# A change to a kernel

A Trainium2 kernel in raw Bass. Each change is traced through the code before it is run; then its result is given, and at the end why.

## The inputs

From the reference program:

~~~python
kernel_name = 'mk_xattn_ffn_d2_seqx_r8_2d5807'
~~~

The reference program's inputs, by name, type and shape:

~~~text
x: float32 [32, 128, 128]
ctx_1024: float32 [32, 128, 128]
L0_xattn_Wq: float32 [128, 128]
L0_xattn_Wk: float32 [128, 128]
L0_xattn_Wv: float32 [128, 128]
L0_xattn_Wo: float32 [128, 128]
L0_ffn_Wg: float32 [128, 8]
L0_ffn_bg: float32 [8]
L0_ffn_W1: float32 [8, 128, 256]
L0_ffn_b1: float32 [8, 256]
L0_ffn_W2: float32 [8, 256, 128]
L0_ffn_b2: float32 [8, 128]
L1_xattn_q_w: float32 [128, 128]
L1_xattn_q_b: float32 [128]
L1_xattn_k_w: float32 [128, 128]
L1_xattn_k_b: float32 [128]
L1_xattn_v_w: float32 [128, 128]
L1_xattn_v_b: float32 [128]
L1_xattn_o_w: float32 [128, 128]
L1_xattn_o_b: float32 [128]
L1_ffn_W1: float32 [512, 128]
L1_ffn_b1: float32 [512]
L1_ffn_W2: float32 [128, 512]
L1_ffn_b2: float32 [128]
~~~

## The kernel

This version passes the check below. Parts that the changes do not touch are left out, as marked.

~~~python
from contextlib import ExitStack
import concourse.bass as bass
from concourse import mybir
F32 = mybir.dt.float32
BF16 = mybir.dt.bfloat16
U32 = mybir.dt.uint32
U16 = mybir.dt.uint16
ACT = mybir.ActivationFunctionType
ALU = mybir.AluOpType
AX = mybir.AxisListType
B, S, D = 32, 128, 128
H = 16
DH = D // H
E = 8
HID = 256
NCH = HID // 128
G = 4
NG = B // G
F = 512
FC = F // 128
WINDOW = 64
EPS = 1e-5
QB = 127.0
MAGIC = 1.5 * 2.0 ** 23
SLOT = 64
ROWS = 6 * DH
Q_L, K_L = 4, 3
# ... lines 28 to 66 left out
def build(nc, t, out):
    ctx = ExitStack()
    with ctx:
        def sb(name, shape, dt=F32):
            return ctx.enter_context(nc.sbuf_tensor(name, shape, dt))
        def ps(name, shape, dt=F32):
            return ctx.enter_context(nc.psum_tensor(name, shape, dt))
        def sem(name):
            return ctx.enter_context(nc.semaphore(name))
        X = sb("X", [128, B, D])
        ctxT = sb("ctxT", [128, B, S])
        ident = sb("ident", [128, 128])
        identb = sb("identb", [128, 128], BF16)
        rope_c = [sb(f"rope_c{i}", [128, 2, DH]) for i in range(2)]
        rope_s = [sb(f"rope_s{i}", [128, 2, DH]) for i in range(2)]
        pick = sb("pick", [128, H, 128], BF16)
        mask = sb("mask", [128, 2, 128], BF16)
        iota = sb("iota", [128, E])
        ones = sb("ones", [1, 128])
        wq = [sb(f"wq{i}", [128, D]) for i in range(2)]
        wkv = [sb(f"wkv{i}", [128, 2 * D]) for i in range(2)]
        wo = [sb(f"wo{i}", [128, D]) for i in range(2)]
        qkvb = sb("qkvb", [1, 3 * D])
        ob = sb("ob", [1, D])
        wg = sb("wg", [128, E])
        bg = sb("bg", [1, E])
        w1 = sb("w1", [128, E, HID])
        b1 = sb("b1", [128, E, NCH])
        w2 = sb("w2", [128, E, NCH, D])
        b2 = sb("b2", [E, D])
# ... lines 97 to 122 left out
        QT = [sb(f"QT{i}", [128, H // 2, 128], BF16) for i in range(2)]
        KT = [sb(f"KT{i}", [128, H // 2, 128], BF16) for i in range(2)]
        V = [sb(f"V{i}", [128, H, 32]) for i in range(4)]
# ... lines 126 to 128 left out
        PT = [sb(f"PT{i}", [128, H // 2, 128]) for i in range(2)]
# ... lines 130 to 132 left out
        onT = sb("onT", [128, 128])
        xg = sb("xg", [128, G, D])
        xgT = [sb(f"xgT{i}", [128, G, 128]) for i in range(2)]
        logit = sb("logit", [128, G, E])
        top = sb("top", [128, G, 8])
        topi = sb("topi", [128, G, 8], U32)
        topf = sb("topf", [128, G, 8])
# ... lines 140 to 148 left out
        combT = [sb(f"combT{i}", [E, G, 128]) for i in range(2)]
        hid = [[sb(f"hid{i}{c}", [128, G, 128]) for c in range(NCH)] for i in range(2)]
# ... lines 151 to 166 left out
        M = [ps(f"M{i}", [128, 512]) for i in range(4)]
        Mb = [m[:, :].bitcast(BF16) for m in M]
        loaded_first = sem("loaded_first")
        loaded_x = sem("loaded_x")
        loaded = sem("loaded")
        consts_pool = sem("consts_pool")
        wabs_ready = sem("wabs_ready")
        wsum_ps = sem("wsum_ps")
        wstep = sem("wstep")
        w_ternary = sem("w_ternary")
        out_done = [sem(f"out_done{i}") for i in range(2)]
        LOADS_FIRST, LOADS_X, LOADS = 16 * 9, 16 * 3, 16 * 20
        stats_ready = [sem(f"stats_ready{i}") for i in range(4)]
        ln_step = [sem(f"ln_step{i}") for i in range(4)]
        ln_ready = [sem(f"ln_ready{i}") for i in range(4)]
        LN_STEPS = 7
        CONSTS = 13
        WARM_UP = 16
        layers = [AttentionEvents(sem, L) for L in range(2)]
        m_xg = sem("m_xg")
        m_xgT_ps = sem("m_xgT_ps")
        m_xgT_sb = sem("m_xgT_sb")
        m_logit_ps = sem("m_logit_ps")
        m_logit_sb = sem("m_logit_sb")
        m_top = sem("m_top")
        m_carry = sem("m_carry")
# ... lines 193 to 201 left out
        m_y_added = sem("m_y_added")
        GATE_STEPS = 9
# ... lines 204 to 223 left out
        def after(eng, s, v):
            if not isinstance(v, int) or v > 0:
                eng.wait_ge(s, v)
        def one(tensor, n):
            return tensor[:, bass.ds(n, 1)].rearrange("p a b -> p (a b)")
        def pipeline(eng, L, step):
            FIRST, LAST, LOOP0, TURNS = -5, B, 3, (5, 6)[L]
            def peeled(n):
                step(n, n % 4, lambda k: 0 <= n + k < B)
            for n in range(FIRST, LOOP0):
                peeled(n)
            if eng is nc.tensor:
                keep_warm(layers[L])
            with eng.Fori(LOOP0, LOOP0 + 4 * (TURNS - 1) + 1, 4) as n:
                for i in range(4):
                    step(n + i, (LOOP0 + i) % 4, lambda k: True)
            for n in range(LOOP0 + 4 * TURNS, LAST + 1):
                peeled(n)
# ... lines 242 to 258 left out
        def _(sp):
            def load(counter, *pairs):
                for dst, src in pairs:
                    sp.dma_start(dst, src).then_inc(counter, 16)
            load(loaded_first, (X[:, 0:4, :], t["x"][:, 0:4, :]), (ident[:, :], t["c_ident"]),
                 (ctxT[:, 0:4, :], t["ctxT"][:, 0:4, :]), (wq[0][:, :], t["wq0"]), (wkv[0][:, :], t["wkv0"]),
                 (rope_c[0][:, :, :], t["c_rope_c0"]), (rope_s[0][:, :, :], t["c_rope_s0"]),
                 (identb[:, :].bitcast(U16), t["c_identb"]), (pick[:, :, :].bitcast(U16), t["c_pick"]))
            load(loaded_x, (X[:, 4:, :], t["x"][:, 4:, :]), (ctxT[:, 4:, :], t["ctxT"][:, 4:, :]),
                 (wo[0][:, :], t["wo0"]))
            load(loaded, (mask[:, 0, :].bitcast(U16), t["c_mask_qk"]), (mask[:, 1, :].bitcast(U16), t["c_mask_kq"]),
                 (rope_c[1][:, :, :], t["c_rope_c1"]), (rope_s[1][:, :, :], t["c_rope_s1"]),
                 (iota[:, :], t["c_iota"]), (wq[1][:, :], t["wq1"]), (wkv[1][:, :], t["wkv1"]),
                 (wo[1][:, :], t["wo1"]), (qkvb[:, :], t["qkvb"]), (ob[:, :], t["ob"]), (wg[:, :], t["wg"]),
                 (bg[:, :], t["bg"]), (w1[:, :, :], t["w1"]), (b1[:, :, :], t["b1"]), (w2[:, :, :, :], t["w2"]),
                 (b2[:, :], t["b2"]), (fw1[:, :], t["fw1"]), (fw2[:, :, :], t["fw2"]),
                 (fb1[:, :], t["fb1"].broadcast_to([128, F])), (fb2[:, :], t["fb2"].broadcast_to([128, D])))
            with sp.Fori(0, B - 1, 2) as n:
                for p in range(2):
                    sp.wait_ge(f_out, n + (p + 1))
                    sp.dma_start(out[:, bass.ds(n + p, 1), :].rearrange("p a b -> p (a b)"),
                                 yout[p][:, :]).then_inc(out_done[p], 16)
            for p in range(2):
                sp.wait_ge(out_done[p], 16 * (B // 2))
        @block.gpsimd
        def _(pool):
            pool.memset(minus_half[:, :], -0.5).then_inc(consts_pool, 1)
            pool.memset(half[:, :], 0.5).then_inc(consts_pool, 1)
            for i in range(2):
                pool.memset(stack[i][:, :, :], 0.0).then_inc(consts_pool, 1)
            for i in range(4):
                pool.memset(V[i][:, :, :], 1.0).then_inc(consts_pool, 1)
            pool.memset(msplit[:, :], 0.0).then_inc(consts_pool, 1)
            pool.memset(ones[:, :], 1.0).then_inc(consts_pool, 1)
            pool.memset(onesq[:, :], 1.0).then_inc(consts_pool, 1)
            pool.memset(absmax[:, :, :], 1.0).then_inc(consts_pool, 1)
            pool.memset(magic[:, :], MAGIC).then_inc(consts_pool, 1)
            pool.wait_ge(consts_pool, CONSTS)
            pool.wait_ge(loaded, LOADS)
            def moments(k, j):
                base = j * LN_STEPS
                at = bass.ds(j * 2, 2)
                pool.wait_ge(stats_ready[k], j * 2 + 2)
                after(pool, ln_ready[k], j * 2)
                if k > 1 and isinstance(j, int) and j == 0:
                    pool.wait_ge(ln_ready[k - 2], B)
                ln_m, ln_d, ln_q, ln_d2, ln_q2, ln_d3, ln_v = ln_tmp[k % 2]
                pool.tensor_tensor(ln_m[:, :], stats[:, at, 1], stats[:, at, 4], ALU.add).then_inc(ln_step[k], 1)
                pool.tensor_tensor(ln_d[:, :], stats[:, at, 1], stats[:, at, 4], ALU.subtract).then_inc(ln_step[k], 1)
                pool.tensor_tensor(ln_q[:, :], stats[:, at, 2], stats[:, at, 5], ALU.add).then_inc(ln_step[k], 1)
                pool.wait_ge(ln_step[k], base + 3)
                pool.tensor_tensor(mean[:, at], ln_m[:, :], half[:, 0:2], ALU.mult).then_inc(ln_ready[k], 1)
                pool.tensor_scalar(ln_d2[:, :], ln_d[:, :], 0.5, None, ALU.mult).then_inc(ln_step[k], 1)
                pool.tensor_scalar(ln_q2[:, :], ln_q[:, :], 1.0 / D, EPS, ALU.mult, ALU.add).then_inc(ln_step[k], 1)
                pool.wait_ge(ln_step[k], base + 5)
                pool.tensor_tensor(ln_d3[:, :], ln_d2[:, :], ln_d2[:, :], ALU.mult).then_inc(ln_step[k], 1)
                pool.wait_ge(ln_step[k], base + 6)
                pool.tensor_tensor(ln_v[:, :], ln_d3[:, :], ln_q2[:, :], ALU.add).then_inc(ln_step[k], 1)
                pool.wait_ge(ln_step[k], base + 7)
                pool.tensor_tensor(rstd[:, at], ln_v[:, :], minus_half[:, 0:2], ALU.pow).then_inc(ln_ready[k], 1)
            def context(a, n, p):
                after(pool, a.proj_ps, n - 1)
                pool.tensor_copy(ctx_now[p][:, :], one(ctxT, n)).then_inc(a.ctx_ready, 1)
            def contexts(a, n):
                context(a, n, 0)
                context(a, n + 1, 1)
            a = layers[0]
            pool.wait_ge(loaded_first, LOADS_FIRST)
            contexts(a, 0)
            moments(0, 0)
            moments(0, 1)
            contexts(a, 2)
            pool.wait_ge(loaded_x, LOADS_X)
            moments(0, 2)
            contexts(a, 4)
            moments(0, 3)
            contexts(a, 6)
            moments(0, 4)
            moments(1, 0)
            with pool.Fori(1, B // 2 - 4) as j:
                moments(0, j + 4)
                contexts(a, j * 2 + 6)
                moments(1, j)
# ... lines 342 to 368 left out
        def _(pe):
            def turn_xn(a, k, p):
                pe.wait_ge(a.xn_ready, k + 1)
                after(pe, a.v_copied, k)
                pe.transpose(M[0][:, 0:128], xn[p % 2][:, :], ident[:, :]).then_inc(a.xnT_ps, 1)
            def project(a, L, k, p):
                pe.wait_ge(a.ctx_ready, k + 1)
                pe.wait_ge(a.xnT_sb, k + 1)
                if L == 1:
                    pe.matmul(M[0][:, 128:512], ones[0:1, :], qkvb[0:1, :], start=True, stop=False,
                              skip_group_check=True)
                pe.matmul(M[0][:, 128:256], xnT[p % 2][:, :], wq[L][:, :], start=(L == 0), stop=True,
                          skip_group_check=True)
                pe.matmul(M[0][:, 256:512], ctx_now[p % 2][:, :], wkv[L][:, :], start=(L == 0), stop=True,
                          skip_group_check=True).then_inc(a.proj_ps, 1)
            def turn_q(a, k, p):
                pe.wait_ge(a.l_ready, k + 1)
                after(pe, a.kT_sb, k)
                for j in range(H // 2):
                    mm = pe.transpose(Mb[1][:, j * 128:(j + 1) * 128],
                                      stack[p % 2][:, 2 * j:2 * j + 2, :].rearrange("p a b -> p (a b)"),
                                      identb[:, :])
                mm.then_inc(a.qT_ps, 1)
            def turn_k(a, k, p):
                pe.wait_ge(a.qT_sb, k + 1)
# ... lines 394 to 416 left out
            def turn_max(a, k):
                pe.wait_ge(a.ms_ready, k + 1)
                after(pe, a.oT_sb, k)
                pe.transpose(Mb[2][:, 0:128], msplit[:, :], identb[:, :]).then_inc(a.mT_ps, 1)
            def scores_turned(a, L, k, p, u):
                pe.wait_ge((a.max0, a.max1)[u], k + 1)
                if u == 0:
                    pe.wait_ge(a.mT_sb, k + 1)
                masked(L, 1, pairs[u])
                for i in range(4):
                    for b in range(2):
                        r, j = 64 * b, 4 * u + i
                        pe.matmul(pairs[u][:, b, i, :], KT[p % 2][r:r + ROWS, j, :], QT[p % 2][r:r + ROWS, j, :],
                                  start=(L == 0), stop=False, skip_group_check=True)
                        mm = pe.matmul(pairs[u][:, b, i, :], pick[r:r + 64, 2 * j + b, :], mT[r:r + 64, :],
                                       start=False, stop=True, skip_group_check=True)
                mm.then_inc((a.st0_ps, a.st1_ps)[u], 1)
            def weighted(a, k, p, u):
# ... lines 435 to 444 left out
                if u == 1:
                    mm.then_inc(a.pv1, 1)
            def turn_o(a, k):
                pe.wait_ge(a.oT_sb, k + 1)
                after(pe, a.x_done, k)
                for j in range(4):
                    mm = pe.transpose(M[3][:, j * 128:(j + 1) * 128], oT[:, j, :], ident[:, :])
                mm.then_inc(a.o_ps, 1)
            def turn_on(a, k):
                pe.wait_ge(a.on_ready, k + 1)
                pe.transpose(M[3][:, 0:128], on[:, :], ident[:, :]).then_inc(a.onT_ps, 1)
            def project_out(a, L, k):
                pe.wait_ge(a.onT_sb, k + 1)
                if L == 1:
                    pe.matmul(M[3][:, 128:256], ones[0:1, :], ob[0:1, :], start=True, stop=False,
                              skip_group_check=True)
                pe.matmul(M[3][:, 128:256], onT[:, :], wo[L][:, :], start=(L == 0), stop=True,
                          skip_group_check=True).then_inc(a.y_ps, 1)
            def attention(L):
                a = layers[L]
                def step(n, p, there):
                    if there(0):
                        scores_turned(a, L, n, p, 0)
                        scores_turned(a, L, n, p, 1)
                    if there(2):
                        turn_q(a, n + 2, p + 2)
                    if there(1):
                        scores(a, L, n + 1, p + 1, 0)
                    if there(4):
                        turn_xn(a, n + 4, p + 4)
                    if there(-1):
                        turn_on(a, n - 1)
                    if there(0):
                        weighted(a, n, p, 0)
                    if there(1):
                        scores(a, L, n + 1, p + 1, 1)
                    if there(0):
                        weighted(a, n, p, 1)
                    if there(2):
                        turn_k(a, n + 2, p + 2)
                    if there(-1):
                        project_out(a, L, n - 1)
                    if there(4):
                        project(a, L, n + 4, p + 4)
                    if there(1):
                        turn_max(a, n + 1)
                    if there(0):
                        turn_o(a, n)
                if L == 0:
                    pe.wait_ge(loaded_x, LOADS_X)
                pipeline(pe, L, step)
            def moe_front(g, p):
                pe.wait_ge(m_xg, (g + 1) * G)
                after(pe, m_xgT_sb, g)
                for b in range(G):
                    mm = pe.transpose(M[0][:, b * 128:(b + 1) * 128], xg[:, b, :], ident[:, :])
                mm.then_inc(m_xgT_ps, 1)
                pe.wait_ge(m_xgT_sb, g + 1)
                after(pe, m_combT_sb, g)
                for b in range(G):
                    pe.matmul(M[1][:, b * E:(b + 1) * E], ones[0:1, :], bg[0:1, :], start=True, stop=False,
                              skip_group_check=True)
                    mm = pe.matmul(M[1][:, b * E:(b + 1) * E], xgT[p][:, b, :], wg[:, :], start=False, stop=True,
                                   skip_group_check=True)
                mm.then_inc(m_logit_ps, 1)
            def moe_comb(g, p):
                pe.wait_ge(m_comb, g + 1)
                for b in range(G):
                    mm = pe.transpose(M[1][0:E, b * 128:(b + 1) * 128], comb[p][:, b, :], ident[:, :])
                mm.then_inc(m_combT_ps, 1)
            def moe_hidden(g, p, e):
                for c in range(NCH):
                    k = e * NCH + c
                    bank = pairs[e % 2][:, c, :, :]
                    after(pe, m_h_sb, g * (E * NCH) + (k - 2 * NCH + 1))
                    pe.matmul(bank, w1[:, e, c * 128:(c + 1) * 128], xgT[p][:, :, :], start=True,
                              stop=True).then_inc(m_h_ps, 1)
            def moe_out(g, e):
                j = e + 1
                after(pe, m_y_added, g * ((E + 1) * G) + (j - 1) * G)
                pe.wait_ge(m_h_sb, g * (E * NCH) + (e + 1) * NCH)
                for b in range(G):
                    for c in range(NCH):
                        mm = pe.matmul(M[2 + j % 2][:, b * 128:(b + 1) * 128], hid[e % 2][c][:, b, :],
                                       w2[:, e, c, :], start=(c == 0), stop=(c == NCH - 1), skip_group_check=True)
                mm.then_inc(m_y_ps, 1)
            def moe_bias(g, p):
                pe.wait_ge(m_combT_sb, g + 1)
                after(pe, m_y_added, g * ((E + 1) * G))
                for b in range(G):
                    mm = pe.matmul(M[2][:, b * 128:(b + 1) * 128], combT[p][:, b, :], b2[:, :], start=True,
                                   stop=True, skip_group_check=True)
                mm.then_inc(m_y_ps, 1)
            def moe():
                def step(g, p, front=True):
                    moe_bias(g, p)
                    moe_hidden(g, p, 0)
                    for e in range(1, E):
                        moe_hidden(g, p, e)
                        moe_out(g, e - 1)
                        if front and e == 2:
                            moe_front(g + 1, 1 - p)
                        if front and e == 5:
                            moe_comb(g + 1, 1 - p)
                    moe_out(g, E - 1)
                moe_front(0, 0)
                moe_comb(0, 0)
                step(0, 0)
                pe.wait_ge(wabs_ready, 2)
                pe.wait_ge(m_combT_sb, 2)
                pe.matmul(M[1][:, 0:2], onesq[:, :], wsum[:, :], start=True, stop=True).then_inc(wsum_ps, 1)
                pe.wait_ge(wstep, 1)
                with pe.Fori(1, NG - 2, 2) as g:
                    step(g, 1)
                    step(g + 1, 0)
                step(NG - 1, 1, front=False)
# ... lines 561 to 567 left out
            def ffn_down(n):
# ... lines 569 to 575 left out
                for c in range(FC):
                    mm = pe.matmul(M[3][:, 0:128], hqT[:, c, :], fw2q[:, c, :], start=(c == 0), stop=(c == FC - 1))
                mm.then_inc(f_y_ps, 1)
            def ffn():
                def step(n, p, there):
                    if there(-1):
                        ffn_down(n - 1)
                    if there(2):
                        ffn_up(n + 2)
                ffn_pipeline(pe, step)
            pe.wait_ge(loaded_first, LOADS_FIRST)
            pe.wait_ge(consts_pool, CONSTS)
            attention(0)
            pe.wait_ge(loaded, LOADS)
            moe()
            attention(1)
            pe.wait_ge(w_ternary, 2)
            ffn()
        @block.scalar
        def _(act):
# ... lines 596 to 630 left out
            def attention(L):
                a = layers[L]
                def step(n, p, there):
                    if there(3):
                        v_out(a, n + 3, p + 3)
                    if there(0):
                        exps(a, n, 0)
                        exps(a, n, 1)
                    if there(2):
                        qT_out(a, n + 2, p + 2)
                    if there(3):
                        high_parts(a, n + 3, p + 3)
                    if there(4):
                        xnT_out(a, n + 4, p + 4)
                    if there(-1):
                        onT_out(a, n - 1)
                    if there(0):
                        oT_out(a, n)
                    if there(2):
                        kT_out(a, n + 2, p + 2)
                pipeline(act, L, step)
            def moe_front(g, p):
                act.wait_ge(m_xgT_ps, g + 1)
                act.copy(xgT[p][:, :, :], M[0][:, :].rearrange("p (b q) -> p b q", b=G)).then_inc(m_xgT_sb, 1)
            def moe_gate(g):
                act.wait_ge(m_gate, g * GATE_STEPS + 1)
                act.activation(egap[:, :], gap[:, :], ACT.Exp).then_inc(m_egap, 1)
            def moe_combT(g, p):
                act.wait_ge(m_combT_ps, g + 1)
                act.copy(combT[p][:, :, :], M[1][0:E, :].rearrange("p (b q) -> p b q", b=G)).then_inc(m_combT_sb, 1)
            def moe_relu(g, e):
                for c in range(NCH):
                    act.wait_ge(m_h_ps, g * (E * NCH) + (e * NCH + c + 1))
                    after(act, m_y_ps, g * (E + 1) + e)
                    act.activation(hid[e % 2][c][:, :, :], pairs[e % 2][:, c, :, :], ACT.Relu,
                                   bias=b1[:, e, c:c + 1]).then_inc(m_h_sb, 1)
            def moe():
                def step(g, p, front=True):
                    moe_relu(g, 0)
                    for e in range(1, E):
                        moe_relu(g, e)
                        if front and e == 2:
                            moe_front(g + 1, 1 - p)
                            moe_gate(g + 1)
                        if front and e == 5:
                            moe_combT(g + 1, 1 - p)
                moe_front(0, 0)
                moe_gate(0)
                moe_combT(0, 0)
                step(0, 0)
                with act.Fori(1, NG - 2, 2) as g:
                    step(g, 1)
                    step(g + 1, 0)
                step(NG - 1, 1, front=False)
# ... lines 685 to 699 left out
            def ffn():
                def step(n, p, there):
                    if there(-1):
                        ffn_turned_h(n - 1)
                    if there(1):
                        ffn_gelu(n + 1, 1 - p)
                    if there(0):
                        ffn_round(n, p)
                    if there(2):
                        ffn_turned_x(n + 2)
                ffn_pipeline(act, step)
# ... lines 711 to 717 left out
        def _(dve):
# ... lines 719 to 781 left out
            O = M[3][:, :].rearrange("p (h d) -> p h d", h=H)
# ... lines 783 to 793 left out
            def first_stats(k):
                dve.bn_stats(one(stats, k), one(X, k)).then_inc(stats_ready[0], 1)
            def next_stats(a, ln, k):
                dve.wait_ge(a.x_done, k + 1)
                dve.bn_stats(one(stats, k), one(X, k)).then_inc(stats_ready[ln], 1)
            def attention(L):
                a = layers[L]
                def step(n, p, there):
                    if there(2):
                        rest(a, n + 2, p + 2)
                    if there(3):
                        rotate(a, L, n + 3)
                    if there(2):
                        middle_parts(a, n + 2, p + 2)
                    if there(-1):
                        denominators(a, n - 1)
                    if there(2):
                        low_parts(a, n + 2, p + 2)
                    if there(3):
                        rotated(a, n + 3)
                    if there(-1):
                        divide(a, n - 1)
                    if there(1):
                        maxima(a, n + 1, 0)
                        maxima(a, n + 1, 1)
                        max_high(a, n + 1)
                    if there(5):
                        normalise(a, L, n + 5, p + 5)
                    if there(1):
                        max_low(a, n + 1)
                    if there(-1):
                        residual(a, n - 1)
                    if there(1):
                        mT_out(a, n + 1)
                    if there(-1):
                        next_stats(a, 2 * L + 1, n - 1)
                    if L == 0 and there(9):
                        if isinstance(n, int) and n == -5:
                            dve.wait_ge(loaded_x, LOADS_X)
                        first_stats(n + 9)
                pipeline(dve, L, step)
            def moe_front(g, p):
                dve.wait_ge(ln_ready[1], g * G + G)
                after(dve, m_xgT_ps, g)
                for b in range(G):
                    normalised(xg[:, b, :], g * G + b).then_inc(m_xg, 1)
            def moe_gate(g, p):
                base = g * GATE_STEPS
                k = [0]
                def step(ins):
                    k[0] += 1
                    ins.then_inc(m_gate, 1)
                dve.wait_ge(m_logit_ps, g + 1)
                dve.tensor_copy(logit[:, :, :], M[1][:, 0:G * E].rearrange("p (b e) -> p b e", b=G)
                                ).then_inc(m_logit_sb, 1)
                dve.wait_ge(m_logit_sb, g + 1)
                after(dve, m_carry, 2 * g)
                dve.memset(carry[:, 0:1], 0.0).then_inc(m_carry, 1)
                for b in range(G):
                    dve.max(top[:, b, :], logit[:, b, :]).then_inc(m_top, 1)
                dve.wait_ge(m_top, (g + 1) * G)
                after(dve, m_carry, 2 * g)
                dve.memset(carry[:, 1:2], 0.0).then_inc(m_carry, 1)
                for b in range(G):
                    dve.max_index(topi[:, b, :], top[:, b, :], logit[:, b, :]).then_inc(m_topi, 1)
                after(dve, m_egap, g)
                step(dve.tensor_tensor(gap[:, :], top[:, :, 1], top[:, :, 0], ALU.subtract))
                dve.wait_ge(m_topi, (g + 1) * G)
                step(dve.tensor_copy(topf[:, :, :], topi[:, :, :]))
                dve.wait_ge(m_egap, g + 1)
                step(dve.tensor_scalar(egap1[:, :], egap[:, :], 1.0, None, ALU.add))
                dve.wait_ge(m_gate, base + 3)
                step(dve.reciprocal(w_first[:, :], egap1[:, :]))
                wide = iota[:, :].unsqueeze(1).broadcast_to([128, G, E])
                step(dve.tensor_tensor(pick1[:, :, :], wide, topf[:, :, 0:1].broadcast_to([128, G, E]), ALU.is_equal))
                step(dve.tensor_tensor(pick2[:, :, :], wide, topf[:, :, 1:2].broadcast_to([128, G, E]), ALU.is_equal))
                dve.wait_ge(m_gate, base + 6)
                step(dve.tensor_tensor(w_second[:, :], egap[:, :], w_first[:, :], ALU.mult))
                step(dve.tensor_tensor(pick1[:, :, :], pick1[:, :, :],
                                       w_first[:, :].unsqueeze(2).broadcast_to([128, G, E]), ALU.mult))
                dve.wait_ge(m_gate, base + 8)
                step(dve.tensor_tensor(pick2[:, :, :], pick2[:, :, :],
                                       w_second[:, :].unsqueeze(2).broadcast_to([128, G, E]), ALU.mult))
                assert k[0] == GATE_STEPS
                dve.wait_ge(m_gate, base + 9)
                dve.tensor_tensor(comb[p][:, :, :], pick1[:, :, :], pick2[:, :, :], ALU.add).then_inc(m_comb, 1)
            def moe_add(g, p, j):
                base = g * ((E + 1) * G)
                dve.wait_ge(m_y_ps, g * (E + 1) + (j + 1))
                for b in range(G):
                    after(dve, m_y_added, base + ((j - 1) * G + b + 1) if j > 0 else 0)
                    if j > 0:
                        dve.wait_ge(m_comb, g + 1)
                    Y = M[2 + j % 2][:, b * 128:(b + 1) * 128]
                    x = one(X, g * G + b)
                    if j == 0:
                        dve.tensor_tensor(x, Y, x, ALU.add).then_inc(m_y_added, 1)
                    else:
                        dve.scalar_tensor_tensor(x, Y, comb[p][:, b, j - 1:j], x, ALU.mult,
                                                 ALU.add).then_inc(m_y_added, 1)
            def moe_stats(g):
                dve.wait_ge(m_y_added, (g + 1) * ((E + 1) * G))
                for b in range(G):
                    dve.bn_stats(one(stats, g * G + b), one(X, g * G + b)).then_inc(stats_ready[2], 1)
            def moe():
                def step(g, p, front=True):
                    moe_add(g, p, 0)
                    for e in range(1, E):
                        moe_add(g, p, e)
                        if front and e == 1:
                            moe_front(g + 1, 1 - p)
                        if front and e == 2:
                            moe_gate(g + 1, 1 - p)
                    moe_add(g, p, E)
                    moe_stats(g)
                moe_front(0, 0)
                moe_gate(0, 0)
                step(0, 0)
                ternary_weights()
                with dve.Fori(1, NG - 2, 2) as g:
                    step(g, 1)
                    step(g + 1, 0)
                step(NG - 1, 1, front=False)
# ... lines 917 to 920 left out
            def ffn_x_max(n, p):
                dve.wait_ge(f_xn, n + 1)
                dve.tensor_reduce(absmax[:, p, 0:1], fxn[:, :], AX.X, ALU.max,
                                  apply_absolute_value=True).then_inc(f_x_max, 1)
            def ffn_h_max(n, p):
                dve.wait_ge(f_gelu, n + 1)
                dve.tensor_reduce(absmax[:, p, 1:2], hact[p][:, :], AX.X, ALU.max,
                                  apply_absolute_value=True).then_inc(f_h_max, 1)
            def ffn_scales(n, p, there, between):
                if there(2):
                    dve.wait_ge(f_x_max, n + 3)
                if there(0):
                    dve.wait_ge(f_h_max, n + 1)
                dve.tensor_scalar(unit[:, p, :], absmax[:, p, :], EPS, 1.0 / QB, ALU.max, ALU.mult).then_inc(f_unit, 1)
                between()
                dve.wait_ge(f_unit, n + 3)
                dve.reciprocal(inverse[:, p, :], unit[:, p, :]).then_inc(f_inverse, 1)
                dve.tensor_tensor(outscale[:, p, :], unit[:, p, :], wscale[:, :], ALU.mult).then_inc(f_outscale, 1)
            def ffn_round_x(n, p):
                dve.wait_ge(f_inverse, n + 1)
                dve.tensor_scalar(fxr[:, :], fxn[:, :], inverse[:, p, 0:1], MAGIC, ALU.mult, ALU.add).then_inc(f_xr, 1)
                dve.wait_ge(f_xr, n + 1)
                after(dve, f_xqT_ps, n)
                dve.tensor_scalar(fxq[:, :], fxr[:, :], MAGIC, QB, ALU.subtract, ALU.min).then_inc(f_xq, 1)
            def ffn_hidden(n, p):
                dve.wait_ge(f_h_ps, n + 1)
                dve.wait_ge(f_outscale, n + 1)
                after(dve, f_gelu, n - 1)
                dve.scalar_tensor_tensor(hpre[p][:, :], M[1][:, :], outscale[:, p, 0:1], fb1[:, :], ALU.mult,
                                         ALU.add).then_inc(f_hpre, 1)
            def ffn_round_h(n):
                dve.wait_ge(f_hr, n + 1)
                after(dve, f_hqT_ps, n)
                dve.tensor_scalar(hq[:, :], hround[:, :], MAGIC, QB, ALU.subtract, ALU.min).then_inc(f_hq, 1)
            def ffn_out(n, p):
                dve.wait_ge(f_y_ps, n + 1)
                dve.wait_ge(f_xb, n + 1)
                dve.wait_ge(f_outscale, n + 3)
                after(dve, out_done[p], (n - p) * 8)
                dve.scalar_tensor_tensor(yout[p][:, :], M[3][:, 0:128], outscale[:, p, 1:2], xb[:, :], ALU.mult,
                                         ALU.add).then_inc(f_out, 1)
            def ffn():
                def step(n, p, there):
                    q = 1 - p
                    def previous_out():
                        if there(-1):
                            ffn_out(n - 1, q)
                    if there(-1):
                        ffn_round_h(n - 1)
                    if there(2):
                        ffn_normalise(n + 2, p)
                    if there(0):
                        ffn_h_max(n, p)
                    if there(2):
                        ffn_x_max(n + 2, p)
                    if there(1):
                        ffn_hidden(n + 1, q)
                    if there(0) or there(2):
                        ffn_scales(n, p, there, previous_out)
                    else:
                        previous_out()
                    if there(2):
                        ffn_round_x(n + 2, p)
                ffn_pipeline(dve, step)
            def ternary_weights():
                for i, w in enumerate((fw1[:, :], fw2[:, :, :].rearrange("p c d -> p (c d)"))):
                    dve.tensor_reduce(wsum[:, i:i + 1], w, AX.X, ALU.add, apply_absolute_value=True).then_inc(wabs_ready, 1)
                dve.wait_ge(wsum_ps, 1)
                dve.tensor_scalar(wscale[:, :], M[1][:, 0:2], 1.0 / (D * F), EPS, ALU.mult, ALU.max).then_inc(wstep, 1)
                dve.wait_ge(wstep, 1)
                dve.reciprocal(wrecip[:, :], wscale[:, :]).then_inc(wstep, 1)
                dve.wait_ge(wstep, 2)
                for i, (w, wqt) in enumerate(((fw1[:, :], fw1q[:, :]),
                                              (fw2[:, :, :].rearrange("p c d -> p (c d)"),
                                               fw2q[:, :, :].rearrange("p c d -> p (c d)")))):
                    dve.tensor_scalar(w, w, wrecip[:, i:i + 1], MAGIC, ALU.mult, ALU.add).then_inc(wstep, 1)
                    dve.wait_ge(wstep, 3 + 2 * i)
                    dve.tensor_scalar(wtmp[:, :], w, MAGIC, 1.0, ALU.subtract, ALU.min).then_inc(wstep, 1)
                    dve.wait_ge(wstep, 4 + 2 * i)
                    last = dve.tensor_scalar(wqt, wtmp[:, :], -1.0, None, ALU.max)
                    last.then_inc(w_ternary, 1)
                    dve.wait_ge(w_ternary, 1 + i)
# ... lines 1003 to 1011 left out
def constants():
# ... lines 1013 to 1026 left out
    pick = np.zeros((2, 64, H, 128), np.float32)
# ... lines 1028 to 1036 left out
    out["c_iota"] = np.tile(np.arange(E, dtype=np.float32), (128, 1))
    return out
def kernel(**inputs):
# ... lines 1040 to 1045 left out
    arrays = {
# ... lines 1047 to 1051 left out
        "wq1": a["L1_xattn_q_w"].T,
        "wkv1": np.concatenate([a["L1_xattn_k_w"].T, a["L1_xattn_v_w"].T], 1),
        "wo1": a["L1_xattn_o_w"].T,
        "qkvb": np.concatenate([a["L1_xattn_q_b"], a["L1_xattn_k_b"], a["L1_xattn_v_b"]])[None],
        "ob": a["L1_xattn_o_b"][None],
        "wg": a["L0_ffn_Wg"],
        "bg": a["L0_ffn_bg"][None],
        "w1": a["L0_ffn_W1"].transpose(1, 0, 2),
        "b1": a["L0_ffn_b1"].reshape(E, NCH, 128).transpose(2, 0, 1),
        "w2": a["L0_ffn_W2"].reshape(E, NCH, 128, D).transpose(2, 0, 1, 3),
# ... lines 1062 to 1070 left out
    t = {k: nc.dram_tensor(f"in_{k}", v.shape, mb.dt.from_np(v.dtype), kind="ExternalInput").ap()
         for k, v in arrays.items()}
    out = nc.dram_tensor("out_x", (S, B, D), mb.dt.float32, kind="ExternalOutput").ap()
# ... lines 1074 to 1077 left out
~~~

## The check

Each version is built for the chip and then run in the instruction-level simulator with its race detector on. The run must end, and the outputs must be finite and agree with the reference within bounds. A version can fail by a data race, a semaphore race, a deadlock, NaN or inf, wrong values, a read of memory that it has not written, or a refusal by the build. The simulator fills memory that was never written with NaN and refuses most reads of bytes that still belong to an earlier tile.

## Change 1, to the kernel above

~~~diff
--- before.py
+++ after.py
@@ -82,14 +82,16 @@
         pick = sb("pick", [128, H, 128], BF16)
         mask = sb("mask", [128, 2, 128], BF16)
         iota = sb("iota", [128, E])
-        ones = sb("ones", [1, 128])
         wq = [sb(f"wq{i}", [128, D]) for i in range(2)]
         wkv = [sb(f"wkv{i}", [128, 2 * D]) for i in range(2)]
         wo = [sb(f"wo{i}", [128, D]) for i in range(2)]
-        qkvb = sb("qkvb", [1, 3 * D])
-        ob = sb("ob", [1, D])
+        biases = sb("biases", [1, 4 * D])
+        bias_rest = sb("bias_rest", [1, 2, 4 * D])
+        bias_parts = sb("bias_parts", [1, 3, 4 * D], BF16)
+        bias3 = sb("bias3", [3, 4 * D], BF16)
+        ones3 = sb("ones3", [3, 128], BF16)
         wg = sb("wg", [128, E])
-        bg = sb("bg", [1, E])
+        bg = sb("bg", [E, 1])
         w1 = sb("w1", [128, E, HID])
         b1 = sb("b1", [128, E, NCH])
         w2 = sb("w2", [128, E, NCH, D])
@@ -133,6 +135,7 @@
         onT = sb("onT", [128, 128])
         xg = sb("xg", [128, G, D])
         xgT = [sb(f"xgT{i}", [128, G, 128]) for i in range(2)]
+        lT = sb("lT", [E, G, 128])
         logit = sb("logit", [128, G, E])
         top = sb("top", [128, G, 8])
         topi = sb("topi", [128, G, 8], U32)
@@ -170,12 +173,15 @@
         loaded_x = sem("loaded_x")
         loaded = sem("loaded")
         consts_pool = sem("consts_pool")
+        bias_step = sem("bias_step")
+        bias3_ready = sem("bias3_ready")
         wabs_ready = sem("wabs_ready")
         wsum_ps = sem("wsum_ps")
         wstep = sem("wstep")
         w_ternary = sem("w_ternary")
         out_done = [sem(f"out_done{i}") for i in range(2)]
-        LOADS_FIRST, LOADS_X, LOADS = 16 * 9, 16 * 3, 16 * 20
+        LOADS_FIRST, LOADS_X, LOADS = 16 * 8, 16 * 4, 16 * 18
+        AHEAD = 8
         stats_ready = [sem(f"stats_ready{i}") for i in range(4)]
         ln_step = [sem(f"ln_step{i}") for i in range(4)]
         ln_ready = [sem(f"ln_ready{i}") for i in range(4)]
@@ -186,6 +192,8 @@
         m_xg = sem("m_xg")
         m_xgT_ps = sem("m_xgT_ps")
         m_xgT_sb = sem("m_xgT_sb")
+        m_lT_ps = sem("m_lT_ps")
+        m_lT_sb = sem("m_lT_sb")
         m_logit_ps = sem("m_logit_ps")
         m_logit_sb = sem("m_logit_sb")
         m_top = sem("m_top")
@@ -260,19 +268,22 @@
             def load(counter, *pairs):
                 for dst, src in pairs:
                     sp.dma_start(dst, src).then_inc(counter, 16)
-            load(loaded_first, (X[:, 0:4, :], t["x"][:, 0:4, :]), (ident[:, :], t["c_ident"]),
-                 (ctxT[:, 0:4, :], t["ctxT"][:, 0:4, :]), (wq[0][:, :], t["wq0"]), (wkv[0][:, :], t["wkv0"]),
+            load(loaded_first, (X[:, 0:AHEAD, :], t["x"][:, 0:AHEAD, :]), (ident[:, :], t["c_ident"]),
+                 (ctxT[:, 0:AHEAD, :], t["ctxT"][:, 0:AHEAD, :]), (wq[0][:, :], t["wq0"]), (wkv[0][:, :], t["wkv0"]),
                  (rope_c[0][:, :, :], t["c_rope_c0"]), (rope_s[0][:, :, :], t["c_rope_s0"]),
-                 (identb[:, :].bitcast(U16), t["c_identb"]), (pick[:, :, :].bitcast(U16), t["c_pick"]))
-            load(loaded_x, (X[:, 4:, :], t["x"][:, 4:, :]), (ctxT[:, 4:, :], t["ctxT"][:, 4:, :]),
-                 (wo[0][:, :], t["wo0"]))
+                 (identb[:, :].bitcast(U16), t["c_identb"]))
+            load(loaded_x, (pick[:, :, :].bitcast(U16), t["c_pick"]), (X[:, AHEAD:, :], t["x"][:, AHEAD:, :]),
+                 (ctxT[:, AHEAD:, :], t["ctxT"][:, AHEAD:, :]), (wo[0][:, :], t["wo0"]))
             load(loaded, (mask[:, 0, :].bitcast(U16), t["c_mask_qk"]), (mask[:, 1, :].bitcast(U16), t["c_mask_kq"]),
                  (rope_c[1][:, :, :], t["c_rope_c1"]), (rope_s[1][:, :, :], t["c_rope_s1"]),
                  (iota[:, :], t["c_iota"]), (wq[1][:, :], t["wq1"]), (wkv[1][:, :], t["wkv1"]),
-                 (wo[1][:, :], t["wo1"]), (qkvb[:, :], t["qkvb"]), (ob[:, :], t["ob"]), (wg[:, :], t["wg"]),
+                 (wo[1][:, :], t["wo1"]), (biases[:, :], t["biases"]), (wg[:, :], t["wg"]),
                  (bg[:, :], t["bg"]), (w1[:, :, :], t["w1"]), (b1[:, :, :], t["b1"]), (w2[:, :, :, :], t["w2"]),
                  (b2[:, :], t["b2"]), (fw1[:, :], t["fw1"]), (fw2[:, :, :], t["fw2"]),
                  (fb1[:, :], t["fb1"].broadcast_to([128, F])), (fb2[:, :], t["fb2"].broadcast_to([128, D])))
+            sp.wait_ge(bias_step, 5)
+            for i in range(3):
+                sp.dma_start(bias3[i:i + 1, :], bias_parts[0:1, i, :]).then_inc(bias3_ready, 16)
             with sp.Fori(0, B - 1, 2) as n:
                 for p in range(2):
                     sp.wait_ge(f_out, n + (p + 1))
@@ -289,12 +300,11 @@
             for i in range(4):
                 pool.memset(V[i][:, :, :], 1.0).then_inc(consts_pool, 1)
             pool.memset(msplit[:, :], 0.0).then_inc(consts_pool, 1)
-            pool.memset(ones[:, :], 1.0).then_inc(consts_pool, 1)
+            pool.memset(ones3[:, :], 1.0).then_inc(consts_pool, 1)
             pool.memset(onesq[:, :], 1.0).then_inc(consts_pool, 1)
             pool.memset(absmax[:, :, :], 1.0).then_inc(consts_pool, 1)
             pool.memset(magic[:, :], MAGIC).then_inc(consts_pool, 1)
             pool.wait_ge(consts_pool, CONSTS)
-            pool.wait_ge(loaded, LOADS)
             def moments(k, j):
                 base = j * LN_STEPS
                 at = bass.ds(j * 2, 2)
@@ -328,13 +338,13 @@
             moments(0, 0)
             moments(0, 1)
             contexts(a, 2)
-            pool.wait_ge(loaded_x, LOADS_X)
             moments(0, 2)
             contexts(a, 4)
             moments(0, 3)
             contexts(a, 6)
             moments(0, 4)
             moments(1, 0)
+            pool.wait_ge(loaded_x, LOADS_X)
             with pool.Fori(1, B // 2 - 4) as j:
                 moments(0, j + 4)
                 contexts(a, j * 2 + 6)
@@ -375,7 +385,7 @@
                 pe.wait_ge(a.ctx_ready, k + 1)
                 pe.wait_ge(a.xnT_sb, k + 1)
                 if L == 1:
-                    pe.matmul(M[0][:, 128:512], ones[0:1, :], qkvb[0:1, :], start=True, stop=False,
+                    pe.matmul(M[0][:, 128:512], ones3[:, :], bias3[:, 0:3 * D], start=True, stop=False,
                               skip_group_check=True)
                 pe.matmul(M[0][:, 128:256], xnT[p % 2][:, :], wq[L][:, :], start=(L == 0), stop=True,
                           skip_group_check=True)
@@ -456,13 +466,15 @@
             def project_out(a, L, k):
                 pe.wait_ge(a.onT_sb, k + 1)
                 if L == 1:
-                    pe.matmul(M[3][:, 128:256], ones[0:1, :], ob[0:1, :], start=True, stop=False,
+                    pe.matmul(M[3][:, 128:256], ones3[:, :], bias3[:, 3 * D:], start=True, stop=False,
                               skip_group_check=True)
                 pe.matmul(M[3][:, 128:256], onT[:, :], wo[L][:, :], start=(L == 0), stop=True,
                           skip_group_check=True).then_inc(a.y_ps, 1)
             def attention(L):
                 a = layers[L]
                 def step(n, p, there):
+                    if L == 0 and isinstance(n, int) and n == 0:
+                        pe.wait_ge(loaded_x, LOADS_X)
                     if there(0):
                         scores_turned(a, L, n, p, 0)
                         scores_turned(a, L, n, p, 1)
@@ -490,22 +502,21 @@
                         turn_max(a, n + 1)
                     if there(0):
                         turn_o(a, n)
-                if L == 0:
-                    pe.wait_ge(loaded_x, LOADS_X)
                 pipeline(pe, L, step)
-            def moe_front(g, p):
+            def moe_turn_x(g):
                 pe.wait_ge(m_xg, (g + 1) * G)
-                after(pe, m_xgT_sb, g)
+                after(pe, m_lT_sb, g)
                 for b in range(G):
                     mm = pe.transpose(M[0][:, b * 128:(b + 1) * 128], xg[:, b, :], ident[:, :])
                 mm.then_inc(m_xgT_ps, 1)
+            def moe_logits(g, p):
                 pe.wait_ge(m_xgT_sb, g + 1)
+                pe.matmul(M[0][0:E, :], wg[:, :], xgT[p][:, :, :], start=True, stop=True).then_inc(m_lT_ps, 1)
+            def moe_turn_logits(g):
+                pe.wait_ge(m_lT_sb, g + 1)
                 after(pe, m_combT_sb, g)
                 for b in range(G):
-                    pe.matmul(M[1][:, b * E:(b + 1) * E], ones[0:1, :], bg[0:1, :], start=True, stop=False,
-                              skip_group_check=True)
-                    mm = pe.matmul(M[1][:, b * E:(b + 1) * E], xgT[p][:, b, :], wg[:, :], start=False, stop=True,
-                                   skip_group_check=True)
+                    mm = pe.transpose(M[1][:, b * E:(b + 1) * E], lT[:, b, :], ident[0:E, 0:E])
                 mm.then_inc(m_logit_ps, 1)
             def moe_comb(g, p):
                 pe.wait_ge(m_comb, g + 1)
@@ -519,35 +530,41 @@
                     after(pe, m_h_sb, g * (E * NCH) + (k - 2 * NCH + 1))
                     pe.matmul(bank, w1[:, e, c * 128:(c + 1) * 128], xgT[p][:, :, :], start=True,
                               stop=True).then_inc(m_h_ps, 1)
-            def moe_out(g, e):
+            def moe_out(g, p, e):
                 j = e + 1
                 after(pe, m_y_added, g * ((E + 1) * G) + (j - 1) * G)
                 pe.wait_ge(m_h_sb, g * (E * NCH) + (e + 1) * NCH)
                 for b in range(G):
                     for c in range(NCH):
-                        mm = pe.matmul(M[2 + j % 2][:, b * 128:(b + 1) * 128], hid[e % 2][c][:, b, :],
+                        mm = pe.matmul(M[2 + (j + p) % 2][:, b * 128:(b + 1) * 128], hid[e % 2][c][:, b, :],
                                        w2[:, e, c, :], start=(c == 0), stop=(c == NCH - 1), skip_group_check=True)
                 mm.then_inc(m_y_ps, 1)
             def moe_bias(g, p):
                 pe.wait_ge(m_combT_sb, g + 1)
-                after(pe, m_y_added, g * ((E + 1) * G))
+                after(pe, m_y_added, g * ((E + 1) * G) - G)
                 for b in range(G):
-                    mm = pe.matmul(M[2][:, b * 128:(b + 1) * 128], combT[p][:, b, :], b2[:, :], start=True,
+                    mm = pe.matmul(M[2 + p][:, b * 128:(b + 1) * 128], combT[p][:, b, :], b2[:, :], start=True,
                                    stop=True, skip_group_check=True)
                 mm.then_inc(m_y_ps, 1)
             def moe():
                 def step(g, p, front=True):
+                    moe_hidden(g, p, 0)
                     moe_bias(g, p)
-                    moe_hidden(g, p, 0)
                     for e in range(1, E):
                         moe_hidden(g, p, e)
-                        moe_out(g, e - 1)
+                        moe_out(g, p, e - 1)
                         if front and e == 2:
-                            moe_front(g + 1, 1 - p)
-                        if front and e == 5:
+                            moe_turn_x(g + 1)
+                        if front and e == 3:
+                            moe_logits(g + 1, 1 - p)
+                        if front and e == 4:
+                            moe_turn_logits(g + 1)
+                        if front and e == 6:
                             moe_comb(g + 1, 1 - p)
-                    moe_out(g, E - 1)
-                moe_front(0, 0)
+                    moe_out(g, p, E - 1)
+                moe_turn_x(0)
+                moe_logits(0, 0)
+                moe_turn_logits(0)
                 moe_comb(0, 0)
                 step(0, 0)
                 pe.wait_ge(wabs_ready, 2)
@@ -588,6 +605,7 @@
             attention(0)
             pe.wait_ge(loaded, LOADS)
             moe()
+            pe.wait_ge(bias3_ready, 16 * 3)
             attention(1)
             pe.wait_ge(w_ternary, 2)
             ffn()
@@ -652,6 +670,10 @@
             def moe_front(g, p):
                 act.wait_ge(m_xgT_ps, g + 1)
                 act.copy(xgT[p][:, :, :], M[0][:, :].rearrange("p (b q) -> p b q", b=G)).then_inc(m_xgT_sb, 1)
+            def moe_logits(g):
+                act.wait_ge(m_lT_ps, g + 1)
+                act.activation(lT[:, :, :], M[0][0:E, :].rearrange("p (b q) -> p b q", b=G), ACT.Identity,
+                               bias=bg[:, 0:1]).then_inc(m_lT_sb, 1)
             def moe_gate(g):
                 act.wait_ge(m_gate, g * GATE_STEPS + 1)
                 act.activation(egap[:, :], gap[:, :], ACT.Exp).then_inc(m_egap, 1)
@@ -671,10 +693,14 @@
                         moe_relu(g, e)
                         if front and e == 2:
                             moe_front(g + 1, 1 - p)
+                        if front and e == 3:
+                            moe_logits(g + 1)
+                        if front and e == 4:
                             moe_gate(g + 1)
-                        if front and e == 5:
+                        if front and e == 6:
                             moe_combT(g + 1, 1 - p)
                 moe_front(0, 0)
+                moe_logits(0)
                 moe_gate(0)
                 moe_combT(0, 0)
                 step(0, 0)
@@ -828,7 +854,7 @@
                     if there(-1):
                         next_stats(a, 2 * L + 1, n - 1)
                     if L == 0 and there(9):
-                        if isinstance(n, int) and n == -5:
+                        if isinstance(n, int) and n + 9 == AHEAD:
                             dve.wait_ge(loaded_x, LOADS_X)
                         first_stats(n + 9)
                 pipeline(dve, L, step)
@@ -884,7 +910,7 @@
                     after(dve, m_y_added, base + ((j - 1) * G + b + 1) if j > 0 else 0)
                     if j > 0:
                         dve.wait_ge(m_comb, g + 1)
-                    Y = M[2 + j % 2][:, b * 128:(b + 1) * 128]
+                    Y = M[2 + (j + p) % 2][:, b * 128:(b + 1) * 128]
                     x = one(X, g * G + b)
                     if j == 0:
                         dve.tensor_tensor(x, Y, x, ALU.add).then_inc(m_y_added, 1)
@@ -902,7 +928,7 @@
                         moe_add(g, p, e)
                         if front and e == 1:
                             moe_front(g + 1, 1 - p)
-                        if front and e == 2:
+                        if front and e == 4:
                             moe_gate(g + 1, 1 - p)
                     moe_add(g, p, E)
                     moe_stats(g)
@@ -910,6 +936,7 @@
                 moe_gate(0, 0)
                 step(0, 0)
                 ternary_weights()
+                split_biases()
                 with dve.Fori(1, NG - 2, 2) as g:
                     step(g, 1)
                     step(g + 1, 0)
@@ -962,9 +989,9 @@
             def ffn():
                 def step(n, p, there):
                     q = 1 - p
-                    def previous_out():
-                        if there(-1):
-                            ffn_out(n - 1, q)
+                    def hidden():
+                        if there(1):
+                            ffn_hidden(n + 1, q)
                     if there(-1):
                         ffn_round_h(n - 1)
                     if there(2):
@@ -973,15 +1000,25 @@
                         ffn_h_max(n, p)
                     if there(2):
                         ffn_x_max(n + 2, p)
-                    if there(1):
-                        ffn_hidden(n + 1, q)
                     if there(0) or there(2):
-                        ffn_scales(n, p, there, previous_out)
-                    else:
-                        previous_out()
+                        ffn_scales(n, p, there, hidden)
+                    if there(-1):
+                        ffn_out(n - 1, q)
                     if there(2):
                         ffn_round_x(n + 2, p)
                 ffn_pipeline(dve, step)
+            def split_biases():
+                dve.tensor_copy(bias_parts[:, 0, :], biases[:, :]).then_inc(bias_step, 1)
+                dve.wait_ge(bias_step, 1)
+                dve.tensor_tensor(bias_rest[:, 0, :], biases[:, :], bias_parts[:, 0, :], ALU.subtract
+                                  ).then_inc(bias_step, 1)
+                dve.wait_ge(bias_step, 2)
+                dve.tensor_copy(bias_parts[:, 1, :], bias_rest[:, 0, :]).then_inc(bias_step, 1)
+                dve.wait_ge(bias_step, 3)
+                dve.tensor_tensor(bias_rest[:, 1, :], bias_rest[:, 0, :], bias_parts[:, 1, :], ALU.subtract
+                                  ).then_inc(bias_step, 1)
+                dve.wait_ge(bias_step, 4)
+                dve.tensor_copy(bias_parts[:, 2, :], bias_rest[:, 1, :]).then_inc(bias_step, 1)
             def ternary_weights():
                 for i, w in enumerate((fw1[:, :], fw2[:, :, :].rearrange("p c d -> p (c d)"))):
                     dve.tensor_reduce(wsum[:, i:i + 1], w, AX.X, ALU.add, apply_absolute_value=True).then_inc(wabs_ready, 1)
@@ -1052,10 +1089,9 @@
         "wq1": a["L1_xattn_q_w"].T,
         "wkv1": np.concatenate([a["L1_xattn_k_w"].T, a["L1_xattn_v_w"].T], 1),
         "wo1": a["L1_xattn_o_w"].T,
-        "qkvb": np.concatenate([a["L1_xattn_q_b"], a["L1_xattn_k_b"], a["L1_xattn_v_b"]])[None],
-        "ob": a["L1_xattn_o_b"][None],
+        "biases": np.concatenate([a[f"L1_xattn_{x}_b"] for x in "qkvo"])[None],
         "wg": a["L0_ffn_Wg"],
-        "bg": a["L0_ffn_bg"][None],
+        "bg": a["L0_ffn_bg"][:, None],
         "w1": a["L0_ffn_W1"].transpose(1, 0, 2),
         "b1": a["L0_ffn_b1"].reshape(E, NCH, 128).transpose(2, 0, 1),
         "w2": a["L0_ffn_W2"].reshape(E, NCH, 128, D).transpose(2, 0, 1, 3),
~~~

### Trace

1. The diff in order.
 - SBUF: `ones`, `qkvb`, `ob` go. `biases`, `bias_rest`, `bias_parts`, `bias3`, `ones3` and `lT` come. `bg` becomes [E, 1].
 - Semaphores: `bias_step`, `bias3_ready`, `m_lT_ps`, `m_lT_sb`. The totals become 16 * 8, 16 * 4 and 16 * 18. `AHEAD = 8`.
 - SP: `pick` moves to the second group, X and ctxT split at 8, one `biases` load replaces two, and three SBUF copies fill `bias3`.
 - Pool: memset of `ones3`, removal of `wait_ge(loaded, LOADS)`, later `loaded_x` wait.
 - PE: bf16 bias matmuls, `loaded_x` wait at n == 0, router logits through M[0] and `lT`, bank parity (j + p) % 2 on M[2]/M[3], `bias3_ready` wait.
 - ACT: `moe_logits`, moved gate and combT turns.
 - DVE: `loaded_x` wait at k == 8, gate at e == 4, `split_biases`, `ffn_hidden` passed as `between`.
 - Host: `biases`, `bg` transposed.

2. Load counts. `loaded_first`: X, ident, ctxT, wq0, wkv0, rope_c0, rope_s0, identb make 8, matching 16 * 8. `loaded_x`: pick, X, ctxT, wo0 make 4, matching 16 * 4.
 `loaded`: mask 0, mask 1, rope_c1, rope_s1 (4); iota, wq1, wkv1 (7); wo1, biases, wg (10); bg, w1, b1, w2 (14); b2, fw1, fw2 (17); fb1, fb2 (19). The old list, with qkvb and ob separate, has 20, matching the old 16 * 20. One load left, so the new total is 19 * 16 = 304, while `LOADS` is 16 * 18 = 288. The constant is one DMA short.

3. Does anything make 288 meaningful? `load` issues all 19 back to back on SP, each with `.then_inc(counter, 16)`, and no wait stands between them. PE waits `pe.wait_ge(loaded, LOADS)` before `moe()`. The Trainium skill's DMA page says that completion is not FIFO per issuing engine, and that with several DMAs in flight on one semaphore a later DMA's increments can fill the count of an earlier one. So any 18 transfers' worth of increments can meet 288. The missing one may be wg, w1, fb2 or any other. Attention over 32 items stands before the wait, but elapsed time is not an ordering. This stays open as a fault.

4. Do other waits cover the missing DMA? The old Pool stream waited for the full `loaded` before its first `moments`, and DVE's later work follows `ln_ready`; that wait is now removed. The printed users (iota after `m_logit_ps`, b1 after `m_h_ps`, bg after `m_lT_ps`, fw1 after moe step 0) all inherit PE's wait only. With 304 they would be ordered; with 288 they are not. No printed line waits for 304.

5. Early data. Pool reads ctxT[0..7] in `contexts(a, 0..6)`, all inside AHEAD, and waits on `loaded_x` before j = 1, which reads ctxT[8]. DVE calls first_stats(4) at n = -5 and first_stats(8) at n = -1, where n + 9 == 8 fires the wait; n is a Python int there. PE first uses `pick` at n = 0 in `scores_turned`, behind the moved wait, and wo0 at n = 1. The body of `scores` is left out. Closed on printed lines.

6. Bias parts. DVE increments `bias_step` 1 to 5 with a wait before each dependent operation. SP waits 5, then copies three rows; PE waits 48 = 3 * 16, the full total, before attention(1). `ones3` is written by Pool and CONSTS stays 13. `ones3` [3, 128] and `bias3` [3, 4D] are both bf16 at partition 0, and M[0][:, 128:512] takes 384 columns. `biases` itself is among the 19 loads, so its DVE read inherits the doubt of step 3.

7. Router. `moe_turn_x(g)` writes M[0] after `m_lT_sb` g. `moe_logits` writes M[0][0:E] after `m_xgT_sb` g + 1, so ACT has finished reading the bank. ACT fills `lT` after `m_lT_ps`; the transposes into M[1] wait `m_lT_sb` g + 1 and `m_combT_sb` g. ACT's overwrite of `lT` for g + 1 follows a PE matmul later than those transposes, and the skill says matmuls complete in program order. `bg` [E, 1] matches 8 partitions. Closed.

8. Banks. For g with parity p, bias uses M[2 + p]. The previous group, parity 1 - p, used M[2 + p] at j = 7 and M[3 - p] at j = 8. Waiting for base - G covers j = 7, and moe_out j = 1 waits base, which covers j = 8. At g = 0 the value is -4 and skipped. At g = 7, j = 8 lands in M[3], and DVE uses the same formula. Closed.

9. Circular waits. PE at e = 3 gives `m_lT_ps`, ACT answers at e = 3, PE at e = 4 gives `m_logit_ps`, and DVE gates after add 4, which needs only moe_out(3), issued before it. ACT's gate follows relu 4. PE at e = 6 needs `m_comb` and `hidden(6)` needs relu 4. No cycle.

10. FFN. `ffn_hidden(n + 1)` waits `f_outscale` n + 2; the scales of step n - 1 gave it. At n = -1, there(2) holds, so `between` is called. `ffn_out(n - 1)` waits n + 2 likewise. Closed.

11. Ranking. Banks, router and bias parts close. The short `LOADS` is certain in the code: the first consequence is PE's wait at 288, which different increments out of 304 can meet. An unordered read of the last load, such as fb2 in the FFN, comes later in the run and is the other form it could take. The forecast is a semaphore race at that wait, with a data race as second choice.

Verdict before the run: it fails with a semaphore race (chance of passing: 4 in 100).

### Result

The version failed with a semaphore race.

~~~text
SemaphoreRace: Activation (I-5423) waits for semaphore $102 loaded >= 288, which can be met by SP (I-64) (incremented it to 16), SP (I-65) (incremented it to 32), SP (I-66) (incremented it to 48), SP (I-67) (incremented it to 64), SP (I-68) (incremented it to 80), SP (I-69) (incremented it to 96), SP (I-70) (incremented it to 112), SP (I-71) (incremented it to 128), SP (I-72) (incremented it to 144), SP (I-73) (incremented it to 160), SP (I-74) (incremented it to 176), SP (I-75) (incremented it to 192), SP (I-76) (incremented it to 208), SP (I-77) (incremented it to 224), SP (I-78) (incremented it to 240), SP (I-79) (incremented it to 256), SP (I-80) (incremented it to 272), SP (I-81) (incremented it to 288) and also by SP (I-65) (incremented it to 32), SP (I-66) (incremented it to 48), SP (I-67) (incremented it to 64), SP (I-68) (incremented it to 80), SP (I-69) (incremented it to 96), 
~~~

## Trying a fix

Steps 2 and 3 found this fault. The message's threshold of 288 on loaded is LOADS = 16 * 18, against 19 loads in the third group; the waiter named is Activation (I-5423), a wait in left-out lines, where step 11 expected PE's. The total has to be 16 * 19.

~~~diff
--- before.py
+++ after.py
@@ -181,5 +181,5 @@
         w_ternary = sem("w_ternary")
         out_done = [sem(f"out_done{i}") for i in range(2)]
-        LOADS_FIRST, LOADS_X, LOADS = 16 * 8, 16 * 4, 16 * 18
+        LOADS_FIRST, LOADS_X, LOADS = 16 * 8, 16 * 4, 16 * 19
         AHEAD = 8
         stats_ready = [sem(f"stats_ready{i}") for i in range(4)]
~~~

With 304 every wait that uses LOADS needs all 19 transfers, so only one set of increments can meet it, and no later DMA increments loaded. The first two totals already match their lists of 8 and 4. No deadlock arises, since SP issues all 19 without a wait. The remaining risk is a fault hidden by the first one, likely in the left-out lines or in the removed Pool wait; the router, banks and bias parts closed in the trace. Chance of passing: 88 in 100.

The patched version passed the check.

The pass confirms that the total of 19 loads was the whole fault the check could see; the patched version was not run on a chip. The patch cures it: each wait on `LOADS` now needs all 19 transfers, the one count on this shared semaphore that shows any given load to have landed. It keeps the whole change. The fear of a hidden fault in left-out lines or in the removed Pool wait did not come true.

## Why change 1 failed

The rule comes from the message and the code, and the DMA page of the Trainium skill agrees: completion is not FIFO per issuing engine, and only the full count means that all data landed. In the passing kernel 20 loads met `16 * 20`, so every increment was needed. With 19 loads and a threshold of 288, increments are left over that are ordered neither after the wait nor after the increments it counted.

A chip could be harmed too, since a consumer may pass the wait while one weight or bias is still arriving. Whether timing would expose that is not run.

The trace in hindsight. The forecast was right. Steps 2 and 3 decided it.

Step 4 is false in "all inherit PE's wait only": the message shows Activation waiting on `loaded` itself. Step 11 is false in "the first consequence is PE's wait at 288": the reported wait is Activation's.

Step 10 rested partly on left-out `ffn_pipeline`, and step 5 on left-out `scores`. The patched version keeps the moved waits, the router with its transposes of `lT`, the bank parity and the bias split, and it passed, which supports the closings of steps 5 to 10 in the simulator only.

To carry over. When a change merges, adds or drops DMAs in a group that shares one semaphore, recount the transfers and compare 16 times that count with the awaited constant; a smaller constant lets different subsets of completions meet the wait, unless the increments left over are ordered after the wait or after those it counts.
